# A change to a kernel

A Trainium2 kernel in Tile. Each change is traced through the code before it is run; then its result is given, and at the end why.

## The inputs

The reference program's inputs, by name, type and shape:

~~~text
x: float32 [3327, 256]
adj: float32 [3327, 3327]
L0_gnn_W1: float32 [64, 256]
L0_gnn_W2: float32 [64, 64]
L0_gnn_W3: float32 [64, 256]
L0_gnn_U1: float32 [2, 256, 256]
L0_gnn_U2: float32 [2, 256, 256]
L0_gnn_ln_g: float32 [256]
L0_gnn_ln_b: float32 [256]
L1_gnn_W_proj: float32 [256, 256]
L1_gnn_b_proj: float32 [256]
L1_gnn_W_gcn: float32 [256, 256]
L1_gnn_b_gcn: float32 [256]
L2_gnn_W: float32 [256, 256]
L2_gnn_a: float32 [512]
L3_gnn_W: float32 [256, 256]
L3_gnn_a: float32 [512, 1]
~~~

## The kernel

This version passes the check below. Parts that the changes do not touch are left out, as marked.

~~~python
import math
from contextlib import ExitStack
import concourse.bass as bass
import concourse.tile as tile
from concourse import bass_isa, mybir
from concourse.masks import make_identity
from concourse._compat import with_exitstack
F32 = mybir.dt.float32
BF16 = mybir.dt.bfloat16
I32 = mybir.dt.int32
U8 = mybir.dt.uint8
I8 = mybir.dt.int8
AF = mybir.ActivationFunctionType
ALU = mybir.AluOpType
AX = mybir.AxisListType
PSUM = bass.MemoryType.PSUM
DRAM = bass.MemoryType.DRAM
P = 128
N = 3327
NT = 26
NP = NT * P
LAST = N - (NT - 1) * P
D = 256
DA = 64
XW = D + 2
HB = NT // 2
QB = [range(0, 7), range(7, 14), range(14, 20), range(20, 26)]
SUB = 1664
ROUNDS = 5
ON_ACT = [2, 1, 1, 2, 1]
JB = 4
FG = 3
ALPHA = 4.5
ALPHA_LAST = 5.5
ONE = 2.0**23
LOG = ONE / math.log(2)
HALF_CHUNKS = [(0, 512), (512, 512), (1024, 512), (1536, 128)]
LAST_ROWS = [(0, LAST - LAST % 16), (LAST - LAST % 16, LAST)]
EPS = 1e-5
TOP_P = 0.9
TOP_K = 700
NEG = -9000000000000000.0
SLOPE = 0.2
GROUP = 3
CHUNKS = [(c, min(512, NP - c)) for c in range(0, NP, 512)]
QUADS = [list(range(j, min(j + 4, NT))) for j in range(0, NT, 4)]
def rows_of(it):
    return P if it < NT - 1 else LAST
# ... lines 49 to 72 left out
):
    nc = tc.nc
    const = ctx.enter_context(tc.tile_pool(name="const", bufs=1))
    small = ctx.enter_context(tc.tile_pool(name="small", bufs=4))
    ps_bufs = {}
    dram = ctx.enter_context(tc.tile_pool(name="dram", bufs=1, space=DRAM))
    ident = const.tile([P, P], F32, name="ident")
    make_identity(nc, ident)
    def ps_big():
        return ps_bufs["pool"].tile([P, 512], F32, tag="big", bufs=ps_bufs["big"], name="ps_big")
    def ps_small():
        return ps_bufs["pool"].tile([P, 512], F32, tag="small", bufs=ps_bufs["small"], name="ps_small")
    def ps_out():
        return ps_bufs["pool"].tile([P, D], F32, tag="out", bufs=2, name="ps_out")
    def bcast_row(ap, n, name, pool):
        t = pool.tile([P, n], F32, name=name)
        nc.sync.dma_start(t, bass.AP(tensor=ap.tensor, offset=ap.offset, ap=[[0, P], [1, n]]))
        return t
    def load_kxn(ap, name, pool):
        t = pool.tile([P, 2, D], F32, name=name)
        nc.sync.dma_start(t, ap.rearrange("(c p) n -> p c n", p=P))
        return t
    def row_t(src, pool, tag, bufs):
        ps = ps_small()
        for c in range(2):
            nc.tensor.transpose(ps[:, c * P : (c + 1) * P], src[:, c * P : (c + 1) * P], ident)
        t = pool.tile([P, 2, P], F32, tag=tag, bufs=bufs, name=tag)
        nc.scalar.copy(t.rearrange("p c r -> p (c r)"), ps[:, :D])
        return t
    def stats_of(dst, src):
        st = small.tile([P, 6], F32, name="bn_st")
        nc.vector.bn_stats(st, src)
        nc.vector.bn_aggr(dst, st)
    def rstd_all(mv, pool, name):
        r = pool.tile([P, NT], F32, name=name)
        nc.vector.tensor_scalar(r, mv[:, :, 1], EPS, None, ALU.add)
        nc.scalar.activation(r, r, AF.Sqrt)
        nc.vector.reciprocal(r, r)
        return r
    def normed(dst, src, mv, rstd, it, relu):
        nc.vector.tensor_scalar(dst, src, mv[:, it, 0:1], rstd[:, it : it + 1], ALU.subtract, ALU.mult)
        if relu:
            nc.vector.tensor_scalar(dst, dst, 0.0, None, ALU.max)
    def weighted_rows(w, wt_pool, rhs, ps, engines):
        for n, quad in enumerate(QUADS):
# ... lines 118 to 120 left out
            wt = wt_pool.tile([P, 512], F32, tag="wt", bufs=3, name="wt")
# ... lines 122 to 130 left out
    def keep_ties(val, t, mthr_of, eq, cs, accum=None):
        nc.vector.tensor_scalar(eq, val, t, None, ALU.is_equal)
        mthr = mthr_of(val)
        nc.vector.tensor_tensor_scan(cs, eq, eq, 0.0, ALU.add, ALU.max)
        nc.vector.scalar_tensor_tensor(eq, cs, mthr, eq, ALU.is_lt, ALU.mult)
        nc.vector.scalar_tensor_tensor(val, eq, t, val, ALU.mult, ALU.add, accum_out=accum)
    zz_d = dram.tile([NP, D], F32, name="zz_d")
    xf_d = dram.tile([NP, D], F32, name="xf_d")
    xf2_d = dram.tile([NP, D], F32, name="xf2_d")
    def layer0_general(l0):
        wp = l0.enter_context(tc.tile_pool(name="l0w", bufs=1))
        xp = l0.enter_context(tc.tile_pool(name="l0x", bufs=2))
        pp = l0.enter_context(tc.tile_pool(name="l0p", bufs=4))
        ap_ = l0.enter_context(tc.tile_pool(name="l0adj", bufs=3))
        jp = l0.enter_context(tc.tile_pool(name="l0junk", bufs=1))
        tp = l0.enter_context(tc.tile_pool(name="l0t", bufs=2))
        sp = l0.enter_context(tc.tile_pool(name="l0s", bufs=2))
        w1s = wp.tile([P, 2, DA], F32, name="w1s")
        nc.sync.dma_start(w1s, w1t.rearrange("(c p) n -> p c n", p=P))
        w2s = wp.tile([DA, 2 * DA], F32, name="w2s")
        w3s = wp.tile([P, 2, 2 * DA], F32, name="w3s")
# ... lines 152 to 154 left out
        u1s = wp.tile([P, 2, 2, D], F32, name="u1s")
        u2s = wp.tile([P, 2, 2, D], F32, name="u2s")
# ... lines 157 to 159 left out
        rr = wp.tile([P, NT], F32, name="rr")
        kt = wp.tile([P, NP], F32, name="kt")
        def x_tile(name):
            return xp.tile([P, NT, XW], F32, tag="x", name=name)
        h = x_tile("h0")
# ... lines 165 to 168 left out
        mv = wp.tile([P, NT, 2], F32, name="mv0")
        for it in range(NT):
            stats_of(mv[:, it, :], h[:, it, :D])
        rstd = rstd_all(mv, wp, "rstd0")
        def keys_of(xt, s, it):
            ps = ps_small()
            for c in range(2):
                nc.tensor.matmul(ps[:, :P], w3s[:, c, :], xt[:, c, :], start=(c == 0), stop=(c == 1))
            b = s * DA
            nc.scalar.copy(kt[b : b + DA, it * P : (it + 1) * P], ps[b : b + DA, :P])
        for it in range(NT):
# ... lines 180 to 182 left out
        def neighbours(s, it, xf):
            acc = ps_bufs["pool"].tile([P, XW], F32, tag="acc", name="acc")
            w = XW if s == 0 else D
            for hb in range(2):
                blk = ap_.tile([P, HB, P], F32, tag="blk", name="blk")
# ... lines 188 to 197 left out
            row = tp.tile([P, D], F32, tag="xf_row", name="xf_row")
# ... lines 199 to 202 left out
        def probabilities(s, it, xa):
# ... lines 204 to 207 left out
            t1 = tp.tile([DA, P], F32, tag="t1", name="t1")
# ... lines 209 to 211 left out
            q = tp.tile([P, P], F32, tag="q", name="q")
            nc.scalar.copy(q, ps[:, :P])
            p = pp.tile([P, NP], F32, tag="p", name="p")
# ... lines 215 to 221 left out
            nmax = small.tile([P, 1], F32, name="nmax")
            nc.vector.tensor_reduce(nmax, p[:, :N], AX.X, ALU.max, negate=True)
            z = small.tile([P, 1], F32, name="z")
# ... lines 225 to 229 left out
        def nucleus(ps_, on_act, between):
            g = len(ps_)
            t = sp.tile([P, GROUP], F32, tag="t", name="t")
            cand = sp.tile([P, GROUP], F32, tag="cand", name="cand")
            ncand = sp.tile([P, GROUP], F32, tag="ncand", name="ncand")
            f = sp.tile([P, GROUP], F32, tag="f", name="f")
            pm = sp.tile([P, GROUP], F32, tag="pm", name="pm")
            base = sp.tile([P, GROUP], F32, tag="base", name="base")
            ga = sp.tile([P, GROUP], F32, tag="ga", name="ga")
            sa = sp.tile([P, GROUP], F32, tag="sa", name="sa")
            nc.vector.memset(t, 2.0**-16)
            def mass(i):
                junk = jp.tile([P, NP], BF16, tag="junk_v", name="junk_v")
                nc.vector.scalar_tensor_tensor(
                    junk, ps_[i], cand[:, i : i + 1], ps_[i], ALU.is_ge, ALU.mult, accum_out=f[:, i : i + 1]
                )
            def mass_act(i):
                c = slice(i, i + 1)
                for func, acc in ((AF.Relu, ga), (AF.Sign, sa)):
                    junk = jp.tile([P, NP], BF16, tag="junk_a", name="junk_a")
                    nc.scalar.activation(junk, ps_[i], func, bias=ncand[:, c], accum_out=acc[:, c])
            def mass_act_end(i):
                c = slice(i, i + 1)
                nc.vector.tensor_scalar(sa[:, c], sa[:, c], float(NP), 0.5, ALU.add, ALU.mult)
                nc.vector.scalar_tensor_tensor(f[:, c], sa[:, c], cand[:, c], ga[:, c], ALU.mult, ALU.add)
            def take(c):
                nc.vector.scalar_tensor_tensor(
                    pm[:, c], f[:, c], TOP_P, cand[:, c], ALU.is_ge, ALU.mult
                )
                nc.vector.tensor_tensor(t[:, c], t[:, c], pm[:, c], ALU.max)
# ... lines 260 to 289 left out
        def keep_nucleus(p, t):
            def ties(val):
                sgt = small.tile([P, 1], F32, name="sgt")
                nc.vector.scalar_tensor_tensor(val, val, t, val, ALU.is_gt, ALU.mult, accum_out=sgt)
                rt = small.tile([P, 1], F32, name="rt")
                nc.vector.reciprocal(rt, t)
                nc.vector.tensor_scalar(sgt, sgt, -1.0, TOP_P, ALU.mult, ALU.add)
                nc.vector.tensor_scalar(sgt, sgt, rt, 1.0, ALU.mult, ALU.add)
                return sgt
            total = small.tile([P, 1], F32, name="total")
            eq = jp.tile([P, NP], BF16, tag="eq", name="eq")
            cs = jp.tile([P, NP], F32, tag="cs", name="cs")
# ... lines 302 to 305 left out
        xa, xf = h, h
        groups = [list(range(i, min(i + GROUP, NT))) for i in range(0, NT, GROUP)]
        for s in range(2):
            xa_next = x_tile("xa1") if s == 0 else None
# ... lines 310 to 312 left out
            for tiles in groups:
                ps_ = [probabilities(s, it, xa) for it in tiles]
                xft = {}
                def between(r):
                    if r % 9 == 4 and r // 9 < len(tiles):
                        it = tiles[r // 9]
                        xft[it] = neighbours(s, it, xf)
                on_act = [len(tiles) - 1] if len(tiles) > 1 else []
                t = nucleus(ps_, on_act, between)
                for i, it in enumerate(tiles):
                    if s == 0:
                        base = h[:, it, :D]
                    else:
                        base = tp.tile([P, D], F32, tag="base", name="base_row")
# ... lines 327 to 332 left out
                    else:
                        row = tp.tile([P, D], F32, tag="xa_row", name="xa_row")
# ... lines 335 to 343 left out
                    zrow = tp.tile([P, D], F32, tag="zrow", name="zrow")
# ... lines 345 to 349 left out
    def layers123_general(g):
        psum = g.enter_context(tc.tile_pool(name="psum_g", bufs=1, space=PSUM))
        ps_bufs.update(pool=psum, big=2, small=2)
        res = g.enter_context(tc.tile_pool(name="res", bufs=1))
        work = g.enter_context(tc.tile_pool(name="work", bufs=2))
        def ps_acc(k):
            return psum.tile([P, D + 1], F32, tag=f"acc{k % 4}", name=f"ps_acc{k % 4}")
        def resident(tag):
            return res.tile([P, NT, D], F32, tag=tag, name=tag)
        wps = load_kxn(w_proj, "wps", res)
        wgs = load_kxn(w_gcn, "wgs", res)
        g_b = bcast_row(ln_g, D, "g_b", res)
        b_b = bcast_row(ln_b, D, "b_b", res)
        bp = res.tile([P, 2], F32, name="bp")
        nc.sync.dma_start(bp, b_proj.rearrange("(c p) -> p c", p=P))
        bg = bcast_row(b_gcn, D, "bg", res)
        def weights_of(w, a, name):
            t = res.tile([P, 2, D + 2], F32, name=name)
            nc.sync.dma_start(t[:, :, :D], w.rearrange("(c p) n -> p c n", p=P))
            ab = work.tile([P, 2 * D], F32, tag="ab", bufs=1, name="ab")
            nc.sync.dma_start(ab, bass.AP(tensor=a.tensor, offset=a.offset, ap=[[0, P], [1, 2 * D]]))
            for c in range(2):
                for k in range(2):
                    junk = work.tile([P, D], F32, tag="junk_w", bufs=1, name="junk_w")
# ... lines 374 to 380 left out
        def rstd_of(mv, name, n):
            r = work.tile([P, 4], F32, tag=name, name=name)
            nc.vector.tensor_scalar(r[:, :n], mv[:, :n, 1], EPS, None, ALU.add)
            nc.scalar.activation(r[:, :n], r[:, :n], AF.Sqrt)
            nc.vector.reciprocal(r[:, :n], r[:, :n])
            return r
        def normed_t(src, mv, rstd, k):
            hr = work.tile([P, D], F32, tag="hr", name="hr")
            nc.vector.tensor_scalar(hr, src, mv[:, k, 0:1], rstd[:, k : k + 1], ALU.subtract, ALU.mult)
            ps = ps_small()
            for c in range(2):
                nc.tensor.transpose(ps[:, c * P : (c + 1) * P], hr[:, c * P : (c + 1) * P], ident)
            t = work.tile([P, 2, P], F32, tag="ht", name="ht")
            nc.scalar.activation(t.rearrange("p c r -> p (c r)"), ps[:, :D], AF.Relu)
            return t
        def stats_tile(name):
            return work.tile([P, 4, 2], F32, tag=name, name=name)
        xs = resident("xs")
        hz = resident("hz")
        nc.gpsimd.memset(xs[:, NT - 1, :], 0.0)
        gw = res.tile([P, NT, D + 1], F32, tag="rhs", bufs=1, name="gw")
# ... lines 402 to 410 left out
        for span in spans:
# ... lines 412 to 424 left out
            for k, it in enumerate(span):
# ... lines 426 to 433 left out
                h2 = work.tile([P, 2, P], F32, tag="h2", name="h2")
# ... lines 435 to 441 left out
        def feat_into(it, po):
            pre = work.tile([P, D], F32, tag="pre", name="pre")
            nc.vector.tensor_tensor(pre, po, bg, ALU.add)
            nc.vector.scalar_tensor_tensor(xn[:, it, :], pre, 0.0, xs[:, it, :], ALU.max, ALU.add)
        def load_adj_rows(pool, it, **kw):
            t = pool.tile([P, NP], F32, tag="adj", name="adj_rows", **kw)
            r = rows_of(it)
            if r < P:
                nc.vector.memset(t, 0.0)
            for r0, r1 in LAST_ROWS if r < P else [(0, P)]:
                nc.sync.dma_start(t[r0:r1, :N], adj[it * P + r0 : it * P + r1, :])
            return t
        with tc.tile_pool(name="l1g", bufs=2) as lg, tc.tile_pool(name="l1g1", bufs=1) as lg1:
            for it in range(NT):
                ar = load_adj_rows(lg, it)
                fl = lg1.tile([P, NP], F32, tag="fl", name="fl")
# ... lines 458 to 463 left out
                t = small.tile([P, 1], F32, name="tk_t")
                cand = small.tile([P, 1], F32, name="tk_cand")
                cnt = small.tile([P, 1], F32, name="tk_cnt")
                base = small.tile([P, 1], F32, name="tk_base")
                junk = lg1.tile([P, NP], BF16, tag="junk", name="junk")
# ... lines 469 to 481 left out
                def ties(val):
                    above = small.tile([P, 1], F32, name="above")
                    nc.vector.tensor_scalar(junk, val, t, None, ALU.is_gt, ALU.add, accum_out=above)
                    nc.vector.scalar_tensor_tensor(val, val, t, val, ALU.is_gt, ALU.mult)
                    nc.vector.tensor_scalar(above, above, -1.0, TOP_K + 1.0, ALU.mult, ALU.add)
                    return above
                eq = lg1.tile([P, NP], BF16, tag="eq", name="eq")
                cs = lg1.tile([P, NP], F32, tag="cs", name="cs")
# ... lines 490 to 493 left out
        def attention(xin, w, eye, finish):
            wh = res.tile([P, NT, D + 1], F32, tag="rhs", bufs=1, name="wh")
            nc.gpsimd.memset(wh[:, :, D:], 1.0)
            sd = res.tile([P, NT, 2], F32, tag="sd", name="sd")
# ... lines 498 to 511 left out
            with tc.tile_pool(name="att", bufs=2) as at, tc.tile_pool(name="att1", bufs=1) as at1:
                dk = at1.tile([P, NP], F32, name="dk")
# ... lines 514 to 520 left out
                low = at1.tile([P, 1], F32, name="low")
# ... lines 522 to 524 left out
                d2 = at1.tile([P, NT], F32, name="d2")
                nc.vector.tensor_scalar(d2, sd[:, :, 1], SLOPE, None, ALU.mult)
                if not eye:
                    part = at1.tile([P, D], F32, name="part")
# ... lines 529 to 532 left out
                    ones = at1.tile([P, P], F32, name="ones")
# ... lines 534 to 536 left out
                    whsum = at1.tile([P, D], F32, name="whsum")
                    nc.scalar.copy(whsum, ps[:, :D])
                def rows_ahead(span):
                    n = len(span)
                    top = at.tile([P, 4], F32, tag="top", name="top")
                    for k, it in enumerate(span):
                        pos = at.tile([P, NP], U8, tag="pos", name="pos_rows")
                        nc.sync.dma_start(pos, pos_d[it])
                        junk = at.tile([P, NP], BF16, tag="junk", bufs=1, name="junk")
# ... lines 546 to 558 left out
                    col = at.tile([P, 2, 4], F32, tag="col", name="col")
                    nc.vector.tensor_tensor(col[:, 0, :n], s, top[:, :n], ALU.subtract)
                    nc.vector.scalar_tensor_tensor(col[:, 1, :n], s, SLOPE, top[:, :n], ALU.mult, ALU.subtract)
                    out_ = at.tile([P, 2, 4 * P], F32, tag="sb", name="sb")
# ... lines 563 to 571 left out
                for i, span in enumerate(spans):
# ... lines 573 to 576 left out
                    for j0 in range(0, NT, JB):
                        nj = min(JB, NT - j0)
                        blk = at.tile([P, 4, JB, P], F32, tag="blk", bufs=3, name="blk_a")
# ... lines 580 to 583 left out
                        for j in range(nj):
# ... lines 585 to 588 left out
                            e1 = at.tile([P, 4 * P], F32, tag="e1", bufs=3, name="e1")
                            e2 = at.tile([P, 4 * P], F32, tag="e2", bufs=3, name="e2")
# ... lines 591 to 604 left out
                    for k, it in enumerate(span):
                        po = pos_[k]
                        den = work.tile([P, 1], F32, tag="den", name="den")
# ... lines 608 to 610 left out
                        else:
                            none = work.tile([P, 1], F32, tag="none", name="none")
# ... lines 613 to 617 left out
                            acc = work.tile([P, D], F32, tag="accs", name="accs")
# ... lines 619 to 621 left out
        def finish2(it, po, rden):
            nc.vector.scalar_tensor_tensor(xs[:, it, :], po, rden, xn[:, it, :], ALU.mult, ALU.add)
        attention(xn, w2l, True, finish2)
        def finish3(it, po, rden):
            v = work.tile([P, D], F32, tag="v", name="v")
            nc.vector.tensor_scalar(v, po, rden, None, ALU.mult)
            e = work.tile([P, D], F32, tag="ev", name="ev")
            nc.vector.tensor_scalar(e, v, 0.0, None, ALU.min)
            nc.scalar.activation(e, e, AF.Exp)
            nc.vector.scalar_tensor_tensor(v, v, 0.0, e, ALU.max, ALU.add)
            o = work.tile([P, D], F32, tag="o", name="o")
            nc.vector.scalar_tensor_tensor(o, v, -1.0, xs[:, it, :], ALU.add, ALU.add)
            for r0, r1 in LAST_ROWS if it == NT - 1 else [(0, P)]:
                nc.sync.dma_start(out[it * P + r0 : it * P + r1, :], o[r0:r1, :])
        attention(xs, w3l, False, finish3)
    left = const.tile([P, 2, 4, NT], F32, name="left")
    counts = const.tile([P, NT], F32, name="counts")
    pos_d = dram.tile([NT, P, NP], U8, name="pos_d")
    spans = [list(range(i, min(i + 4, NT))) for i in range(0, NT, 4)]
    minus_half = const.tile([P, 1], F32, name="minus_half")
    nc.vector.memset(minus_half, -0.5)
    def layers(fast):
        big = fast.enter_context(tc.tile_pool(name="big", bufs=1, reuse_waits="tile"))
        psf = fast.enter_context(tc.tile_pool(name="psum_f", bufs=1, space=PSUM))
        def ps_wide():
            return psf.tile([P, 2 * 512], F32, tag="wide", bufs=2, name="ps_wide")
        def ps_acc():
            return psf.tile([P, 512], F32, tag="acc", name="ps_acc0")
        def ps_out0():
            return psf.tile([P, 512], F32, tag="out", name="ps_out0")
        def ps_row():
            return psf.tile([P, 512], F32, tag="row", bufs=2, name="ps_row")
        def slot(tag, shape, name, dtype=F32):
            return big.tile(shape, dtype, tag=tag, name=name)
        def nodes(tags, w, name):
            ts = [slot(tag, [P, HB, w], f"{name}_{n}") for n, tag in enumerate(tags)]
            return lambda it: ts[it // HB][:, it % HB, :]
        def rows_to_load(it):
            return LAST_ROWS if it == NT - 1 else [(0, P)]
        def transposed(src, dst, relu=False):
            ps = ps_row()
            for c in range(2):
                nc.tensor.transpose(ps[:, c * P : (c + 1) * P], src[:, c * P : (c + 1) * P], ident)
            nc.scalar.activation(dst, ps[:, :D], AF.Relu if relu else AF.Copy)
        def norm_of(src, pool, name):
            mv = pool.tile([P, 2], F32, tag=name, bufs=3, name=name)
            stats_of(mv, src)
            nc.gpsimd.tensor_scalar(mv[:, 1:2], mv[:, 1:2], EPS, None, ALU.add)
            nc.gpsimd.tensor_tensor(mv[:, 1:2], mv[:, 1:2], minus_half, ALU.pow)
            return mv
        def scaled_by(dst, src, mv):
            nc.vector.tensor_scalar(dst, src, mv[:, 0:1], mv[:, 1:2], ALU.subtract, ALU.mult)
        def layer0(wp, mp, ap_, tp, sp):
            def turned(src, tag, bufs):
                t = tp.tile([P, 2, P], F32, tag=tag, bufs=bufs, name=tag)
                transposed(src, t.rearrange("p c r -> p (c r)"))
                return t
            q_d = dram.tile([2, NT, DA, P], F32, name="q_d")
            wkq = wp.tile([P, 2, 2, P], F32, name="wkq")
# ... lines 681 to 684 left out
            w12 = ap_.tile([P, 7 * P], F32, tag="blk", name="w12")
# ... lines 686 to 694 left out
            one8 = wp.tile([P, 8], F32, name="one8")
            nc.vector.memset(one8, 1.0)
            rr = wp.tile([P, NT], F32, name="rr")
            kt = slot("kt", [P, 2, NP // 2], "keys")
            below = slot("bl", [P, NP], "below")
            junk = mp.tile([P, NP], I8, name="junk_a")
            def e_slot(k):
                return slot(f"e{k}", [P, NP], f"e{k}")
            def u_tiles(s):
                pair = []
                for u, name in ((u1t, "u1s"), (u2t, "u2s")):
                    t = wp.tile([P, 2, D], F32, tag=name, name=name)
                    nc.sync.dma_start(t, u[s].rearrange("(c p) n -> p c n", p=P))
                    pair.append(t)
                return pair
            def keys_of(xt, s, it):
                ps = ps_row()
                f, i = divmod(it, HB)
                for c in range(2):
                    nc.tensor.matmul(ps[:, :P], wkq[:, f, c, :], xt[:, c, :], start=(c == 0), stop=(c == 1))
                b, o = f * DA, (1 - f) * DA
                nc.scalar.copy(kt[b : b + DA, s, i * P : (i + 1) * P], ps[b : b + DA, :P])
                qs = tp.tile([P, P], F32, tag="qs", name="qs")
                nc.scalar.copy(qs[o : o + DA, :], ps[o : o + DA, :P])
                nc.sync.dma_start(q_d[s, it], qs[o : o + DA, :])
# ... lines 720 to 724 left out
            for span in spans:
                n = len(span)
                mv = sp.tile([P, 4, 2], F32, tag="mv0", name="mv0")
# ... lines 728 to 739 left out
            def neighbours(s, it, xf):
                acc = ps_acc()
                w = XW if s == 0 else D
                for chunks in QB:
                    n = len(chunks)
                    blk = ap_.tile([P, 7, P], F32, tag="blk", name="blk")
# ... lines 746 to 757 left out
                row = tp.tile([P, D], F32, tag="xf_row", name="xf_row")
# ... lines 759 to 761 left out
            def weighted(s, it, e, norm, xa, xa_next, us):
                if s == 0:
                    base = h(it)[:, :D]
                else:
                    base = tp.tile([P, D], F32, tag="base", bufs=1, name="base_row")
                    nc.sync.dma_start(base, zz_d[it * P : (it + 1) * P, :])
                xf_in = tp.tile([P, D], F32, tag="xf_in", name="xf_in")
                nc.sync.dma_start(xf_in, (xf_d, xf2_d)[s][it * P : (it + 1) * P, :])
                po = ps_out0()[:, :D]
                def products(wt, j0, m):
                    for k in range(m):
                        jc = j0 + k
                        nc.tensor.matmul(
                            po, wt[:, k * P : (k + 1) * P], xa(jc)[:, :D], start=(jc == 0), stop=(jc == NT - 1)
                        )
                ready = None
                for j0 in range(0, NT, 8):
                    m = min(8, NT - j0)
                    pt = ps_wide()
                    for k in range(m):
                        jc = j0 + k
                        nc.tensor.transpose(pt[:, k * P : (k + 1) * P], e[:, jc * P : (jc + 1) * P], ident)
                    wt = tp.tile([P, 8 * P], F32, tag="wt", name="wt")
                    nc.scalar.copy(wt[:, : m * P], pt[:, : m * P])
                    if ready:
                        products(*ready)
                    ready = wt, j0, m
                    yield
                products(*ready)
                if s == 0:
                    row = xa_next(it)[:, :D]
                else:
                    row = tp.tile([P, D], F32, tag="xa_row", bufs=1, name="xa_row")
                nc.scalar.mul(row, po, norm)
                yield
                xt = turned(row, "xt", 2)
                xft = turned(xf_in, "xft", 2)
                yield
                pz = ps_row()
                for n, (lhs, u) in enumerate(((xft, us[0]), (xt, us[1]))):
                    for cc in range(2):
                        nc.tensor.matmul(
                            pz[:, :D], lhs[:, cc, :], u[:, cc, :],
                            start=(n == 0 and cc == 0), stop=(n == 1 and cc == 1),
                        )
                if s == 0:
                    keys_of(xt, 1, it)
                yield
                zrow = tp.tile([P, D], F32, tag="zrow", bufs=1, name="zrow")
                nc.vector.tensor_tensor(zrow, pz[:, :D], base, ALU.add)
                nc.sync.dma_start(zz_d[it * P : (it + 1) * P, :], zrow)
                yield
            PARTS = 4
            def group(s, tiles, xa, xf, xa_next, us, slots, products_of, also):
                g = len(tiles)
                es = []
                def sm(name, n=1):
                    return sp.tile([P, n, FG], F32, tag=name, name=name)
                z, nm = sm("z"), sm("nm")
                def evicted(e, pl, c0, cw, n, mx):
                    parts = [(slice(0, 2), cw, n)] if cw == 512 else [(0, cw, n), (1, cw - 1, n + 1)]
                    for f, w, k in parts:
                        nc.vector.tensor_scalar(
                            e.rearrange("p (f c) -> p f c", f=2)[:, f, c0 : c0 + w],
                            pl.rearrange("p (f c) -> p f c", f=2)[:, f, :w],
                            1.0, None, ALU.mult, ALU.max, accum_out=mx[:, k : k + 1],
                        )
                def scaled(i, e, mx):
                    nc.vector.tensor_reduce(nm[:, 0, i : i + 1], mx, AX.X, ALU.max, negate=True)
                    nc.scalar.activation(
                        e[:, :N], e[:, :N], AF.Exp, bias=nm[:, 0, i : i + 1], accum_out=z[:, 0, i : i + 1]
                    )
                    nc.gpsimd.memset(e[:, N:], 0.0)
                last = None
                for i, it in enumerate(tiles):
                    q = tp.tile([P, P], F32, tag="q", name="q")
# ... lines 838 to 841 left out
                    mx = sp.tile([P, 5], F32, tag="mx", name="mx")
# ... lines 843 to 858 left out
                G = slice(0, g)
                Z = z[:, 0, G]
# ... lines 861 to 901 left out
                nc.vector.scalar_tensor_tensor(v[:, 3, G], T[:, 0, G], 1.0, v[:, 3, G], ALU.is_le, ALU.add)
                yield
                st = sm("st", 4)
                m, d = sm("m", 2), sm("d", 2)
                a1, a2, ncand, ga, sa = sm("a1"), sm("a2"), sm("ncand"), sm("ga"), sm("sa")
                for r in range(ROUNDS):
                    on_act = list(range(g - ON_ACT[r], g)) if g > 1 else []
                    A = slice(on_act[0], g) if on_act else None
                    if on_act:
                        nc.vector.tensor_scalar(ncand[:, 0, A], v[:, 3, A], -1.0, None, ALU.mult)
                    if r >= ROUNDS - len(products_of):
                        also.append(neighbours(s, products_of[r - ROUNDS + len(products_of)], xf))
                    on_act2 = [(i, k) for i in on_act for k in range(2)]
                    on_dve = [i for i in range(g) if i not in on_act]
                    for part in range(PARTS):
                        for i, k in on_act2[part : part + 1]:
                            nc.scalar.activation(
# ... lines 919 to 921 left out
                        for i in on_dve[part : part + 1]:
# ... lines 923 to 925 left out
                            )
                        yield
                    if on_act:
                        nc.vector.scalar_tensor_tensor(sa[:, 0, A], sa[:, 0, A], float(NP), v[:, 3, A], ALU.add, ALU.mult)
# ... lines 930 to 944 left out
                    nc.vector.tensor_tensor(d[:, :, G], st[:, 2:4, G], st[:, 0:2, G], ALU.subtract)
                    al = ALPHA if r < ROUNDS - 1 else ALPHA_LAST
                    nc.vector.scalar_tensor_tensor(a1[:, 0, G], v[:, 3, G], -al, T[:, 0, G], ALU.mult, ALU.add)
                    nc.vector.scalar_tensor_tensor(a1[:, 0, G], a1[:, 0, G], 0.0, st[:, 0, G], ALU.max, ALU.subtract)
# ... lines 949 to 953 left out
                for i, it in enumerate(tiles):
                    e = es[i]
                    c = slice(i, i + 1)
                    w9 = sp.tile([P, 9], F32, tag="w9", name="w9")
                    run8 = sp.tile([P, 8], F32, tag="run8", name="run8")
                    kept8 = sp.tile([P, 8], F32, tag="kept8", name="kept8")
                    least = sp.tile([P, 1], F32, name="least")
# ... lines 961 to 965 left out
                    nc.vector.max(w9[:, 1:9], below)
                    yield
                    nc.vector.tensor_tensor(short, tc_[:, 0, c], bel[:, 0, c], ALU.subtract)
                    nc.vector.tensor_tensor_scan(run8, one8, w9[:, 0:8], short, ALU.mult, ALU.add)
# ... lines 970 to 983 left out
                    nc.vector.reciprocal(tot[:, 0, c], tot[:, 0, c])
                    yield
                    yield
                    also.append(weighted(s, it, e, tot[:, 0, c], xa, xa_next, us))
                    yield
            def overlapped(makers, apart):
                running, also, tick = [], [], 0
                makers = list(makers)
                while makers or running or also:
                    if makers and tick % apart == 0:
                        running.append((makers.pop(0)(also), True))
                    for gen in list(also):
                        if next(gen, "end") == "end":
                            also.remove(gen)
                    running.sort(key=lambda r: not r[1])
                    steps = [(gen, next(gen, "end")) for gen, _ in running]
                    running = [r for r in steps if r[1] != "end"]
                    tick += 1
            groups = [list(range(i, min(i + FG, NT))) for i in range(0, NT, FG)]
            xa1 = nodes(("a0", "a1"), D, "xa1")
            us0 = u_tiles(0)
            overlapped(
                [
                    lambda also, t=t: group(0, t, h, h, xa1, us0, lambda it: e_slot(it % 6), t, also)
                    for t in groups
                ],
                7 * PARTS,
            )
            xf = []
            for f in range(2):
                t = slot(f"e{2 + f}", [P, HB, D], f"xf{f}")
                nc.sync.dma_start(t, xf_d[f * HB * P : (f + 1) * HB * P, :].rearrange("(t p) d -> p t d", p=P))
                xf.append(t)
            us1 = u_tiles(1)
            def slots(it):
                k = it % 6
                return slot(f"h{k - 2}", [P, NP], f"e_h{k}") if k in (2, 3) else e_slot(k)
            def products_of(t):
                return [] if t is groups[-1] else t + groups[-1] if t is groups[-2] else t
            overlapped(
                [
                    lambda also, t=t: group(
                        1, t, xa1, lambda jc: xf[jc // HB][:, jc % HB, :], None, us1, slots,
                        products_of(t), also,
                    )
                    for t in groups
                ],
                7 * PARTS,
            )
            w_1 = [ap_.tile([P, 7 * P], F32, tag="blk", name=f"w_1{n}") for n in range(3)]
            wps, wgs = (t[:, : 2 * D].rearrange("p (c n) -> p c n", c=2) for t in w_1[:2])
            g_b, b_b, bp = w_1[2][:, :D], w_1[2][:, D : 2 * D], w_1[2][:, 2 * D : 2 * D + 2]
            for t, w in ((wps, w_proj), (wgs, w_gcn)):
                nc.sync.dma_start(t, w.rearrange("(c p) n -> p c n", p=P))
            for t, v in ((g_b, ln_g), (b_b, ln_b)):
                nc.sync.dma_start(t, bass.AP(tensor=v.tensor, offset=v.offset, ap=[[0, P], [1, D]]))
            nc.sync.dma_start(bp, b_proj.rearrange("(c p) -> p c", p=P))
            xs_ = nodes(("e2", "e3"), D, "xs")
            gw_ = nodes(("h0", "h1"), D, "gw")
            temps = slot("kt", [P, 4, 3, D], "temps")
            nc.gpsimd.memset(xs_(NT - 1), 0.0)
            for it in range(NT):
                for a, b in rows_to_load(it):
                    nc.sync.dma_start(xs_(it)[a:b], x[it * P + a : it * P + b])
                hz, ht, h2 = (temps[:, it % 4, n, :] for n in range(3))
                nc.sync.dma_start(hz, zz_d[it * P : (it + 1) * P, :])
                scaled_by(hz, hz, norm_of(hz, sp, "mv_z"))
                nc.gpsimd.tensor_tensor(hz, hz, g_b, ALU.mult)
                nc.gpsimd.tensor_tensor(xs_(it), xs_(it), b_b, ALU.add)
                nc.vector.tensor_tensor(xs_(it), xs_(it), hz, ALU.add)
                scaled_by(hz, xs_(it), norm_of(xs_(it), sp, "mv_1"))
                transposed(hz, ht, relu=True)
                ps = ps_row()
                for m in range(2):
                    for c in range(2):
                        nc.tensor.matmul(
                            ps[:, m * P : (m + 1) * P], wps[:, c, m * P : (m + 1) * P],
                            ht[:, c * P : (c + 1) * P], start=(c == 0), stop=(c == 1),
                        )
                for m in range(2):
                    nc.scalar.activation(
                        h2[:, m * P : (m + 1) * P], ps[:, m * P : (m + 1) * P], AF.Tanh, bias=bp[:, m : m + 1]
                    )
                ps = ps_row()
                for c in range(2):
                    nc.tensor.matmul(
                        ps[:, :D], h2[:, c * P : (c + 1) * P], wgs[:, c, :], start=(c == 0), stop=(c == 1)
                    )
                nc.scalar.copy(gw_(it), ps[:, :D])
            return xs_, gw_
        with ExitStack() as l0:
            wp = l0.enter_context(tc.tile_pool(name="f0w", bufs=1, reuse_waits="tile"))
            mp = l0.enter_context(tc.tile_pool(name="f0m", bufs=1, reuse_waits="tile"))
            ap_ = l0.enter_context(tc.tile_pool(name="f0adj", bufs=3, reuse_waits="tile"))
            tp = l0.enter_context(tc.tile_pool(name="f0t", bufs=2, reuse_waits="tile"))
            sp = l0.enter_context(tc.tile_pool(name="f0s", bufs=3, reuse_waits="tile"))
            xs, gw = layer0(wp, mp, ap_, tp, sp)
        late = fast.enter_context(tc.tile_pool(name="late", bufs=1, reuse_waits="tile"))
        def weights_of(w, a, name):
            t = late.tile([P, 2, D + 2], F32, name=name)
            nc.sync.dma_start(t[:, :, :D], w.rearrange("(c p) n -> p c n", p=P))
            ab = late.tile([P, 2 * D], F32, tag="ab", name="ab")
            nc.sync.dma_start(ab, bass.AP(tensor=a.tensor, offset=a.offset, ap=[[0, P], [1, 2 * D]]))
            for c in range(2):
                for k in range(2):
                    junk = late.tile([P, D], F32, tag="fin_a", bufs=2, name="junk_w")
# ... lines 1090 to 1096 left out
        bg = late.tile([P, D], F32, name="bg")
        nc.sync.dma_start(bg, bass.AP(tensor=b_gcn.tensor, offset=b_gcn.offset, ap=[[0, P], [1, D]]))
        class Entry:
            def __init__(self, name, w, wh, dk_tag, eye):
                self.w, self.wh, self.eye = w, wh, eye
                self.sd = late.tile([P, NT, 2], F32, name=f"sd{name}")
                self.d2 = late.tile([P, NT], F32, name=f"d2{name}")
                self.dk = slot(dk_tag, [P, NP], f"dk{name}")
                self.low = late.tile([P, 1], F32, name=f"low{name}")
                for it in range(NT):
                    nc.gpsimd.memset(wh(it)[:, D:], 1.0)
                if not eye:
                    self.part = late.tile([P, D], F32, name="part")
                    nc.gpsimd.memset(self.part, 0.0)
            def tile_in(self, it, src):
                hr = late.tile([P, D], F32, tag="hr", bufs=2, name="hr")
                scaled_by(hr, src, norm_of(src, late, "mv_a"))
                ht = late.tile([P, D], F32, tag="ht", bufs=2, name="ht")
# ... lines 1115 to 1125 left out
                if not self.eye:
                    r = rows_of(it)
                    nc.gpsimd.tensor_tensor(self.part[:r], self.part[:r], self.wh(it)[:r, :D], ALU.add)
            def spread(self, quad):
                pb = ps_spread()
                for k, jc in enumerate(quad):
                    nc.tensor.transpose(
                        pb[:, k * P : (k + 1) * P], self.sd[:, jc, 1:2].to_broadcast([P, P]), ident
                    )
                nc.scalar.copy(self.dk[:, quad[0] * P : (quad[-1] + 1) * P], pb[:, : len(quad) * P])
            def finish(self):
                dk, low = self.dk, self.low
                nc.vector.tensor_reduce(low, dk[:, :N], AX.X, ALU.min)
                nc.vector.tensor_scalar(low, low, -1.0, None, ALU.add)
                nc.vector.tensor_scalar(dk[:, :N], dk[:, :N], low, None, ALU.subtract)
                if not self.eye:
                    ones = late.tile([P, P], F32, name="ones")
                    nc.gpsimd.memset(ones, 1.0)
                    ps = ps_row()
                    nc.tensor.matmul(ps[:, :D], ones, self.part, start=True, stop=True)
                    self.whsum = late.tile([P, D], F32, name="whsum")
                    nc.scalar.copy(self.whsum, ps[:, :D])
        turn = [0]
        def ps_spread():
            turn[0] += 1
            return ps_acc() if turn[0] % 2 else ps_out0()
        xn = nodes(("a0", "a1"), D, "xn")
        places = [slot(f"e{4 + n}", [P, 2, HB * P], f"blk1_{n}") for n in range(2)]
        wh2_b = late.tile([P, HB, D + 1], F32, name="wh2_b")
        wh2_a = slot("kt", [P, HB, D + 1], "wh2_a")
        entry2 = Entry("2", w2l, lambda it: (wh2_a, wh2_b)[it // HB][:, it % HB, :], "bl", True)
        with tc.tile_pool(name="l1", bufs=2, reuse_waits="tile") as l1:
            po2 = None
            for it in range(NT):
# ... lines 1160 to 1180 left out
                pos = l1.tile([P, NP], U8, tag="pos", name="pos")
# ... lines 1182 to 1186 left out
                pre = late.tile([P, D], F32, tag="fin_a", bufs=2, name="pre")
                nc.vector.tensor_tensor(pre, po, bg, ALU.add)
                nc.vector.scalar_tensor_tensor(xn(it), pre, 0.0, xs(it), ALU.max, ALU.add)
        for it in range(NT):
# ... lines 1191 to 1194 left out
        def attention(entry, blks, exps, sbs, masks, finish):
# ... lines 1196 to 1198 left out
            def rows_ahead(span):
                n = len(span)
                top = late.tile([P, 4], F32, tag="top", bufs=2, name="top")
# ... lines 1202 to 1211 left out
            def scores_of(span, top):
# ... lines 1213 to 1221 left out
                col = late.tile([P, 2, 4], F32, tag="col", bufs=2, name="col")
# ... lines 1223 to 1235 left out
            for i, span in enumerate(spans):
# ... lines 1237 to 1269 left out
                for k, it in enumerate(span):
                    po = pos_[k]
                    den = late.tile([P, 1], F32, tag="den", bufs=2, name="den")
# ... lines 1273 to 1275 left out
                    else:
                        none = late.tile([P, 1], F32, tag="none", bufs=2, name="none")
# ... lines 1278 to 1282 left out
                        acc = late.tile([P, D], F32, tag="fin_a", bufs=2, name="accs")
# ... lines 1284 to 1293 left out
        exps.append(tuple(late.tile([P, 4 * P], F32, name=f"exp{q}") for q in range(2)))
# ... lines 1295 to 1298 left out
        def finish2(it, po, rden):
            nc.vector.scalar_tensor_tensor(xn(it), po, rden, xn(it), ALU.mult, ALU.add)
        attention(entry2, blks, exps, sbs, masks, finish2)
        for it in range(NT):
# ... lines 1303 to 1306 left out
        def finish3(it, po, rden):
            v = late.tile([P, D], F32, tag="fin_b", bufs=2, name="v")
            nc.vector.tensor_scalar(v, po, rden, None, ALU.mult)
            e = late.tile([P, D], F32, tag="fin_c", bufs=2, name="ev")
            nc.vector.tensor_scalar(e, v, 0.0, None, ALU.min)
            nc.scalar.activation(e, e, AF.Exp)
            nc.vector.scalar_tensor_tensor(v, v, 0.0, e, ALU.max, ALU.add)
            o = late.tile([P, D], F32, tag="fin_a", bufs=2, name="o")
            nc.vector.scalar_tensor_tensor(o, v, -1.0, xn(it), ALU.add, ALU.add)
            for a, b in rows_to_load(it):
                nc.sync.dma_start(out[it * P + a : it * P + b, :], o[a:b, :])
# ... lines 1318 to 1320 left out
    bad = small.tile([P, 2, NT], F32, name="bad")
    bad2 = small.tile([P, 2, NT], F32, name="bad2")
# ... lines 1323 to 1328 left out
    valid = small.tile([P, 1], F32, name="valid")
# ... lines 1330 to 1333 left out
    some = small.tile([P, 1], F32, name="some")
    nc.vector.tensor_reduce(some, bad, AX.XY, ALU.max)
    some_all = small.tile([P, 1], F32, name="some_all")
    nc.gpsimd.partition_all_reduce(some_all, some, P, bass_isa.ReduceOp.max)
    some_i = small.tile([P, 1], I32, name="some_i")
    nc.vector.tensor_copy(some_i, some_all)
    some_r = nc.values_load(some_i[0:1, 0:1], min_val=0, max_val=1)
    with tc.If(some_r > 0):
        with ExitStack() as l0:
            ps_bufs.update(pool=l0.enter_context(tc.tile_pool(name="psum_b", bufs=1, space=PSUM)), big=3, small=2)
# ... lines 1344 to 1349 left out
):
# ... lines 1351 to 1380 left out
    for name, a in arrays.items():
        a = np.ascontiguousarray(a)
        ins[f"in_{name}"] = a
        aps.append(nc.dram_tensor(f"in_{name}", a.shape, mybir.dt.from_np(a.dtype), kind="ExternalInput").ap())
    aps.append(nc.dram_tensor("out_x", (N, D), F32, kind="ExternalOutput").ap())
# ... lines 1386 to 1389 left out
~~~

## The check

Each version is built for the chip and then run in the instruction-level simulator with its race detector on. The run must end, and the outputs must be finite and agree with the reference within bounds. A version can fail by a data race, a semaphore race, a deadlock, NaN or inf, wrong values, a read of memory that it has not written, or a refusal by the build. The simulator fills memory that was never written with NaN and refuses most reads of bytes that still belong to an earlier tile. Tile gives a tile its slot at its first write; tiles of one tag take their slots in the order in which the code first writes them, while other ready work may be reordered; a deadlock over slots is found when the kernel is built.

## Change 1, to the kernel above

~~~diff
--- before.py
+++ after.py
@@ -986,10 +986,13 @@
                     yield
                     also.append(weighted(s, it, e, tot[:, 0, c], xa, xa_next, us))
                     yield
-            def overlapped(makers, apart):
+            def overlapped(makers, apart, later=(), when=None):
                 running, also, tick = [], [], 0
                 makers = list(makers)
-                while makers or running or also:
+                waiting = dict(enumerate(later))
+                while makers or running or also or waiting:
+                    for k in [k for k in waiting if when(k) <= tick]:
+                        also.append(waiting.pop(k))
                     if makers and tick % apart == 0:
                         running.append((makers.pop(0)(also), True))
                     for gen in list(also):
@@ -1020,29 +1023,26 @@
                 return slot(f"h{k - 2}", [P, NP], f"e_h{k}") if k in (2, 3) else e_slot(k)
             def products_of(t):
                 return [] if t is groups[-1] else t + groups[-1] if t is groups[-2] else t
-            overlapped(
-                [
-                    lambda also, t=t: group(
-                        1, t, xa1, lambda jc: xf[jc // HB][:, jc % HB, :], None, us1, slots,
-                        products_of(t), also,
-                    )
-                    for t in groups
-                ],
-                7 * PARTS,
-            )
-            w_1 = [ap_.tile([P, 7 * P], F32, tag="blk", name=f"w_1{n}") for n in range(3)]
-            wps, wgs = (t[:, : 2 * D].rearrange("p (c n) -> p c n", c=2) for t in w_1[:2])
-            g_b, b_b, bp = w_1[2][:, :D], w_1[2][:, D : 2 * D], w_1[2][:, 2 * D : 2 * D + 2]
-            for t, w in ((wps, w_proj), (wgs, w_gcn)):
-                nc.sync.dma_start(t, w.rearrange("(c p) n -> p c n", p=P))
-            for t, v in ((g_b, ln_g), (b_b, ln_b)):
-                nc.sync.dma_start(t, bass.AP(tensor=v.tensor, offset=v.offset, ap=[[0, P], [1, D]]))
-            nc.sync.dma_start(bp, b_proj.rearrange("(c p) -> p c", p=P))
-            xs_ = nodes(("e2", "e3"), D, "xs")
-            gw_ = nodes(("h0", "h1"), D, "gw")
-            temps = slot("kt", [P, 4, 3, D], "temps")
-            nc.gpsimd.memset(xs_(NT - 1), 0.0)
-            for it in range(NT):
+            made = []
+            def places():
+                if made:
+                    return made
+                w_1 = [ap_.tile([P, 7 * P], F32, tag="blk", name=f"w_1{n}") for n in range(3)]
+                wps, wgs = (t[:, : 2 * D].rearrange("p (c n) -> p c n", c=2) for t in w_1[:2])
+                g_b, b_b, bp = w_1[2][:, :D], w_1[2][:, D : 2 * D], w_1[2][:, 2 * D : 2 * D + 2]
+                for t, w in ((wps, w_proj), (wgs, w_gcn)):
+                    nc.sync.dma_start(t, w.rearrange("(c p) n -> p c n", p=P))
+                for t, v in ((g_b, ln_g), (b_b, ln_b)):
+                    nc.sync.dma_start(t, bass.AP(tensor=v.tensor, offset=v.offset, ap=[[0, P], [1, D]]))
+                nc.sync.dma_start(bp, b_proj.rearrange("(c p) -> p c", p=P))
+                xs_ = nodes(("e2", "e3"), D, "xs")
+                gw_ = nodes(("h0", "h1"), D, "gw")
+                temps = slot("kt", [P, 4, 3, D], "temps")
+                nc.gpsimd.memset(xs_(NT - 1), 0.0)
+                made.extend((wps, wgs, g_b, b_b, bp, xs_, gw_, temps))
+                return made
+            def entered(it):
+                wps, wgs, g_b, b_b, bp, xs_, gw_, temps = places()
                 for a, b in rows_to_load(it):
                     nc.sync.dma_start(xs_(it)[a:b], x[it * P + a : it * P + b])
                 hz, ht, h2 = (temps[:, it % 4, n, :] for n in range(3))
@@ -1050,9 +1050,11 @@
                 scaled_by(hz, hz, norm_of(hz, sp, "mv_z"))
                 nc.gpsimd.tensor_tensor(hz, hz, g_b, ALU.mult)
                 nc.gpsimd.tensor_tensor(xs_(it), xs_(it), b_b, ALU.add)
+                yield
                 nc.vector.tensor_tensor(xs_(it), xs_(it), hz, ALU.add)
                 scaled_by(hz, xs_(it), norm_of(xs_(it), sp, "mv_1"))
                 transposed(hz, ht, relu=True)
+                yield
                 ps = ps_row()
                 for m in range(2):
                     for c in range(2):
@@ -1064,13 +1066,27 @@
                     nc.scalar.activation(
                         h2[:, m * P : (m + 1) * P], ps[:, m * P : (m + 1) * P], AF.Tanh, bias=bp[:, m : m + 1]
                     )
+                yield
                 ps = ps_row()
                 for c in range(2):
                     nc.tensor.matmul(
                         ps[:, :D], h2[:, c * P : (c + 1) * P], wgs[:, c, :], start=(c == 0), stop=(c == 1)
                     )
                 nc.scalar.copy(gw_(it), ps[:, :D])
-            return xs_, gw_
+                yield
+            overlapped(
+                [
+                    lambda also, t=t: group(
+                        1, t, xa1, lambda jc: xf[jc // HB][:, jc % HB, :], None, us1, slots,
+                        products_of(t), also,
+                    )
+                    for t in groups
+                ],
+                7 * PARTS,
+                [entered(it) for it in range(NT)],
+                lambda it: 7 * PARTS * (len(groups) - 1) + (3 * PARTS + it if it < NT - 2 else 14 * PARTS),
+            )
+            return made[5:7]
         with ExitStack() as l0:
             wp = l0.enter_context(tc.tile_pool(name="f0w", bufs=1, reuse_waits="tile"))
             mp = l0.enter_context(tc.tile_pool(name="f0m", bufs=1, reuse_waits="tile"))
~~~

### Trace

1. The diff, hunk by hunk.
 - `overlapped` gains `later` and `when`. Generators in `waiting` join `also` once `when(k) <= tick`.
 - The setup after pass 1 moves into `places()`, which runs once. It touches tag `blk` (three `w_1` tiles), `e2`/`e3` (`xs_`), `h0`/`h1` (`gw_`) and `kt` (`temps`).
 - The loop body becomes the generator `entered(it)`. It touches `zz_d`, `temps[:, it % 4]`, `mv_z`, `mv_1` and PSUM tag `row`.
 - Yields split the body into four stages.
 - The second `overlapped` call moves below these definitions and passes 26 `entered` generators with a tick formula. The return becomes `made[5:7]`.

2. Python level. The tuple is `(wps, wgs, g_b, b_b, bp, xs_, gw_, temps)`, so indices 5 and 6 are `xs_` and `gw_`, and `xs, gw = layer0(...)` unpacks them. The pass 0 call has `later=()`, so `waiting` is empty and `when=None` is never called. The local `places` is a function inside `layer0`; the list `places` in `layers` is another scope. Keys are collected into a list before `pop`, so the dict is not altered during iteration.

3. Tick numbers. `groups` has nine entries; group 7 is 21, 22, 23 and group 8 is 24, 25. `apart` is 28, so group 6 starts at 168, group 7 at 196 and group 8 at 224. `len(groups) - 1` is 8, giving 224 in the formula. `entered(0)` starts at 236, `entered(13)` at 249 and `entered(23)` at 259. Tiles 24 and 25 start at 280.

4. Is `zz_d[it]` read before pass 1 writes it? An early read in trace order would take the pass 0 value. Let p be the ticks before the rounds; some of those lines are left out. The rounds give 5 * 4 = 20 ticks. The tail shows four yields per tile, with `also.append(weighted(...))` after the third. For tile 23 the append is near 196 + p + 31. `weighted` yields four times in the `j0` loop (0, 8, 16, 24), then after the `row` multiply, after `turned` and after `pz`; the `zrow` DMA comes in its eighth step, near 196 + p + 39. The read is at 259, or 196 + 63, so it is later unless p reaches about 23.

5. The same for the other tiles. Tile 20 is written near 168 + p + 39 = 207 + p and read at 256. Tile 0 was written long before. Tile 25, second in group 8, is appended near 224 + p + 27 and written near 224 + p + 35; the read is at 280, which leaves about 20 ticks for p. Two tiles make p shorter there. The extra delay for the last two tiles exists for exactly this dependency. Left-out lines in `group` could hold more yields; the printed ones give the right order.

6. Tag `blk`, three buffers. `places()` takes all three for `w_1` at tick 236, and `entered(25)` still reads them. Would a later `neighbours` want one? That would be a cycle: its `blk` waits for `w_1`, whose last reader waits for `zz_d[25]`, `weighted(25)` and then `xf2_d`. `products_of` gives `[]` for group 8 and five tiles for group 7, appended at r = 0..4. The last append is near 196 + p + 16 = 212 + p. Its four `QB` chunks (yields left out) take perhaps five ticks, ending near 217 + p, before 236 if p is below about 19. With a `q` and four `HALF_CHUNKS` per tile, even one yield per chunk gives p of roughly 15. The margin is thin, but nothing printed breaks it.

7. `e2`/`e3`. In pass 1 `slots` sends `it % 6` of 2 and 3 to `h0`/`h1`, so `e2`/`e3` hold only `xf`. Its readers are the `neighbours` of step 6. `memset(xs_(NT - 1))` waits for their release and feeds none of them.

8. `h0`/`h1`. `gw_(0)` is written at tick 239 in `h0`, last used by tile 20, whose `weighted` starts near 199 + p. `gw_(13)` is written at tick 252 in `h1`, last used by tile 21. That append is near 196 + p + 23, and its transposes of `e` span four steps, to about 223 + p. Even if the copy waited, those transposes use `ps_wide` and never tag `row`, so no cycle forms.

9. `kt`. `temps` needs 4 * 3 * 256 * 4 = 12288 bytes; the keys hold 3328 * 4 = 13312. The first write, at 236, takes the slot after group 8's score matmuls, which began at 224. If some were traced later, would the two block each other? The scores depend on `q_d`, `e0`/`e1` and PSUM, not on `temps`. The `hz` DMA would just wait. `keys_of` runs only for `s == 0`, so nothing refills the keys.

10. `temps[:, it % 4]` with staggered stages. `entered(0)` runs its stages at 236, 237, 238 and 239; its last read of `h2` is in the 239 matmul. `entered(4)` writes slot 0 at 240. For 19 and 23 it is 258 against 259. Tiles 24 and 25 use slots 0 and 1 at 280, after 20 and 21 finish at 259 and 260. Each reuse is traced after its last reader, so Tile orders the WAR.

11. PSUM tag `row`, two buffers. Each `ps_row` in `entered` is filled and evacuated inside one stage. In `weighted`, `pz` lives across one yield, and up to three `entered` rows are first written meanwhile. Can they block it? `zrow` needs `pz`, the already loaded `base` and the `zrow` slot, whose previous release is a DMA. None wait for `entered`, so `pz` frees and the rows follow. No accumulation group in a row tile crosses a yield, and two live tiles do not share a bank.

12. `mv_z` and `mv_1` have three buffers, and each is consumed within its stage by `scaled_by`. No engine or operand changed: `nc.gpsimd` touches only SBUF, and PSUM is read by ScalarE or VectorE. The Trainium skill's PSUM page bars GpSimd and DMA from PSUM, and neither is given it. No tag or size was added, so space is unchanged.

13. Initial bytes. The `w_1` loads and the memset of `xs_(25)` are traced at the first step of `entered(0)`, before all readers. The `LAST_ROWS` DMAs into `xs_(25)` at 280 follow the memset and are ordered as WAW. All 26 generators are drained because the loop continues while `waiting` or `also` is non-empty.

14. Weighing. The riskiest new access is the `zz_d` read at 259 and 280 against `weighted`'s store, closed on the printed counts by `7 * PARTS * (len(groups) - 1) + (3 * PARTS + it if it < NT - 2 else 14 * PARTS)`. Second is the `blk` takeover at 236, closed by `products_of` returning `[]` for group 8. Both rest on unseen yields being few; too many would give a deadlock or stale values. The forecast is a pass.

Verdict before the run: it passes the check (chance of passing: 77 in 100).

### Result

The version passed the check. It also gave the right result on a Trainium2 chip.

## Why change 1 passed

A near version deadlocked:

~~~text
DeadlockException: Deadlock detected!
Tile base_row_7047 (needed by I-7048, InstDMACopy from kernel.py::767) is waiting for a slot of tag 'base' of pool 'f0t' (bufs=1); all of that tag's slots are held by base_row_6914.
Tile xs_0_6487 (needed by I-11590, InstDMACopy from kernel.py::1040) is waiting for a slot of tag 'e2' of pool 'big' (bufs=1); all of that tag's slots are held by xf0_6471.
Tile blk_6660 (needed by I-6661, InstDMACopy from kernel.py::746) is waiting for a slot of tag 'blk' (without tag= or offset=, a tile's tag is its name) of pool 'f0adj' (bufs=3); all of that tag's slots are held by w_10_6479, w_11_6480, w_12_6481.
[cut]
~~~

From that version to this one (the hunks that bear on the fault; one other is left out):

~~~diff
--- before.py
+++ after.py
@@ -1024,17 +1024,24 @@
             def products_of(t):
                 return [] if t is groups[-1] else t + groups[-1] if t is groups[-2] else t
-            w_1 = [ap_.tile([P, 7 * P], F32, tag="blk", name=f"w_1{n}") for n in range(3)]
-            wps, wgs = (t[:, : 2 * D].rearrange("p (c n) -> p c n", c=2) for t in w_1[:2])
-            g_b, b_b, bp = w_1[2][:, :D], w_1[2][:, D : 2 * D], w_1[2][:, 2 * D : 2 * D + 2]
-            for t, w in ((wps, w_proj), (wgs, w_gcn)):
-                nc.sync.dma_start(t, w.rearrange("(c p) n -> p c n", p=P))
-            for t, v in ((g_b, ln_g), (b_b, ln_b)):
-                nc.sync.dma_start(t, bass.AP(tensor=v.tensor, offset=v.offset, ap=[[0, P], [1, D]]))
-            nc.sync.dma_start(bp, b_proj.rearrange("(c p) -> p c", p=P))
-            xs_ = nodes(("e2", "e3"), D, "xs")
-            gw_ = nodes(("h0", "h1"), D, "gw")
-            temps = slot("kt", [P, 4, 3, D], "temps")
-            nc.gpsimd.memset(xs_(NT - 1), 0.0)
+            made = []
+            def places():
+                if made:
+                    return made
+                w_1 = [ap_.tile([P, 7 * P], F32, tag="blk", name=f"w_1{n}") for n in range(3)]
+                wps, wgs = (t[:, : 2 * D].rearrange("p (c n) -> p c n", c=2) for t in w_1[:2])
+                g_b, b_b, bp = w_1[2][:, :D], w_1[2][:, D : 2 * D], w_1[2][:, 2 * D : 2 * D + 2]
+                for t, w in ((wps, w_proj), (wgs, w_gcn)):
+                    nc.sync.dma_start(t, w.rearrange("(c p) n -> p c n", p=P))
+                for t, v in ((g_b, ln_g), (b_b, ln_b)):
+                    nc.sync.dma_start(t, bass.AP(tensor=v.tensor, offset=v.offset, ap=[[0, P], [1, D]]))
+                nc.sync.dma_start(bp, b_proj.rearrange("(c p) -> p c", p=P))
+                xs_ = nodes(("e2", "e3"), D, "xs")
+                gw_ = nodes(("h0", "h1"), D, "gw")
+                temps = slot("kt", [P, 4, 3, D], "temps")
+                nc.gpsimd.memset(xs_(NT - 1), 0.0)
+                made.extend((wps, wgs, g_b, b_b, bp, xs_, gw_, temps))
+                return made
             def entered(it):
+                wps, wgs, g_b, b_b, bp, xs_, gw_, temps = places()
                 for a, b in rows_to_load(it):
                     nc.sync.dma_start(xs_(it)[a:b], x[it * P + a : it * P + b])
~~~

The rule is in the check's text and the message: a tile takes its slot at its first write, in code order within a tag, and a cycle is found at build. The easiest place to break is tag `blk` of `f0adj`, bufs=3, because the three `w_1` tiles take every slot and stay live until `entered(25)`.

In the near version these tiles and their loads stand before the second `overlapped` call, so they are written before any pass 1 `neighbours` block. The message shows it: `blk_6660` waits while `w_10_6479`, `w_11_6480` and `w_12_6481` hold the tag. Their readers in `entered` work on `xs_`, and `xs_0_6487` waits for tag `e2`, held by `xf0_6471`. The readers of `xf` are the `neighbours` calls that lack a `blk`. That closes the cycle. `base_row_7047` behind `base_row_6914` is likely downstream: `weighted` loads `xf2_d`, which the stuck `neighbours` calls fill.

Here `places()` runs at the first step of `entered(0)`, at tick 236. `products_of` gives group 8 nothing and gives group 7 all five remaining tiles, the last appended at 212 + p. With p small enough, as the pass shows it to be, the last `blk` requests precede `w_1` in code order, and `xf` can be released. Before change 1 the same `w_1` lines stood after the whole `overlapped` call.

The trace in hindsight. The forecast was right. Step 6 decided it: it names the cycle over `blk` and the two facts that avoid it, the takeover at 236 and the empty `products_of` for group 8. Step 7 supplies the `e2`/`e3` half. 

Steps 4 to 6 rested on p, whose yields are partly left out, and "p of roughly 15" was a guess. Step 14 ranked the `zz_d` read first and the `blk` takeover second; the near run shows the second to be a real deadlock. The pass settles the doubt that unseen yields might let `neighbours` ask for `blk` after 236, and the right values settle it for stale `zz_d` rows.

To carry over. When a later phase is interleaved into an earlier one, find where its long-lived tiles are first written, and check that every request of the earlier phase for the same tag comes before that in code order, above all when those tiles fill all of the tag's slots.
